# A change to a kernel

A Trainium2 kernel in Tile for eight cores. Each change is traced through the code before it is run; then its result is given, and at the end why.

## The kernel

This version passes the check below.

~~~python
from contextlib import ExitStack
import concourse.bass as bass
from concourse import mybir
from concourse.masks import make_identity
F = mybir.ActivationFunctionType
A = mybir.AluOpType
BF = mybir.dt.bfloat16
F32 = mybir.dt.float32
I32 = mybir.dt.int32
X = mybir.AxisListType.X
ET = mybir.EngineType
PSUM = bass.MemoryType.PSUM
EPS = 1e-5
SAFE = 310.0
def input_shard_spec():
    return {"L0_attn_hidden_states": (("core_a", "core_b", "hbm"), None, None)}
def rsqrt(nc, pool, v, n, name):
    sh = pool.tile([128, n], I32, name=name + "_sh")
    y = pool.tile([128, n], F32, name=name + "_y")
    t = pool.tile([128, n], F32, name=name + "_t")
    nc.vector.tensor_single_scalar(sh[:], v.bitcast(I32), 1, A.arith_shift_right)
    nc.vector.tensor_scalar(y[:].bitcast(I32), sh[:], -1.0, float(0x5F3759DF), A.mult, A.add)
    for _ in range(3):
        nc.vector.tensor_tensor(t[:], y[:], y[:], A.mult)
        nc.vector.scalar_tensor_tensor(t[:], t[:], -0.5, v, A.mult, A.mult)
        nc.vector.scalar_tensor_tensor(y[:], t[:], 1.5, y[:], A.add, A.mult)
    return y
def weave(streams):
    left = [[iter(s), n, 0] for s, n in streams]
    while left:
        one = min(left, key=lambda z: (z[2] + 1) / z[1])
        try:
            next(one[0])
            one[2] += 1
        except StopIteration:
            left.remove(one)
def kernel(tc, ins, outs):
    nc = tc.nc
    x_in = ins["L0_attn_hidden_states"]
    out = outs[0]
    with ExitStack() as es:
        cst = es.enter_context(tc.tile_pool(name="cst", bufs=1))
        wk = es.enter_context(tc.tile_pool(name="wk", bufs=2))
        pp = es.enter_context(tc.tile_pool(name="pp", bufs=1, space=PSUM))
        def ps(tag, bufs, shape, dt=F32):
            return pp.tile(shape, dt, tag=tag, bufs=bufs, name=tag)
        rot = lambda shape, dt=F32: ps("rot", 2, shape, dt)
        sbig = lambda shape, dt=F32: ps("s", 2, shape, dt)
        ctp = lambda shape, dt=F32: ps("ct", 1, shape, dt)
        yp = lambda shape, dt=F32: ps("y", 1, shape, dt)
        x = cst.tile([128, 8, 256], BF, name="x")
        xf = x_in.rearrange("b s h -> (b s) h").rearrange("(t p) h -> p t h", p=128)
        wq = cst.tile([128, 6, 256], BF, name="wq")
        wqv = ins["L0_attn_W_qkv"].rearrange("(t p) h -> p t h", p=128)
        nc.sync.dma_start(out=x[:, 0:4, :], in_=xf[:, 0:4, :])
        nc.scalar.dma_start(out=wq[:], in_=wqv)
        nc.sync.dma_start(out=x[:, 4:8, :], in_=xf[:, 4:8, :])
        wo = cst.tile([128, 2, 256], BF, name="wo")
        nc.scalar.dma_start(out=wo[:], in_=ins["L0_attn_W_out"].rearrange("(t p) h -> p t h", p=128))
        gb = cst.tile([128, 2, 2], BF, name="gb")
        bqp = cst.tile([128, 8], BF, name="bqp")
        bv = cst.tile([128, 2], BF, name="bv")
        rt = cst.tile([128, 2, 8], BF, name="rt")
        bo = cst.tile([1, 256], BF, name="bo")
        nc.vector.memset(bqp[:], 0.0)
        bqv = ins["L0_attn_b_qkv"]
        with nc.allow_non_contiguous_dma(reason="small vectors"):
            nc.gpsimd.dma_start(out=gb[:, 0, :], in_=ins["L0_attn_ln_gamma"].rearrange("(c p) -> p c", p=128))
            nc.gpsimd.dma_start(out=gb[:, 1, :], in_=ins["L0_attn_ln_beta"].rearrange("(c p) -> p c", p=128))
            for g in range(4):
                nc.gpsimd.dma_start(
                    out=bqp[32 * g : 32 * g + 16, :],
                    in_=bqv[0:512].rearrange("(t g d) -> g d t", g=4, d=16)[g],
                )
            nc.sync.dma_start(out=bv[:], in_=bqv[512:768].rearrange("(c p) -> p c", p=128))
            nc.sync.dma_start(out=rt[:], in_=ins["L0_ffn_router_kernel_DE"].rearrange("(c p) e -> p c e", p=128))
        nc.sync.dma_start(out=bo[:], in_=ins["L0_attn_b_out"][None, :])
        wg = cst.tile([128, 8, 2, 512], BF, name="wg")
        wu = cst.tile([128, 8, 2, 512], BF, name="wu")
        wd = cst.tile([128, 8, 4, 256], BF, name="wd")
        for e in range(8):
            nc.sync.dma_start(out=wg[:, e], in_=ins["L0_ffn_kernel_gating_EDF"][e].rearrange("(c p) f -> p c f", p=128))
            nc.sync.dma_start(out=wu[:, e], in_=ins["L0_ffn_kernel_up_EDF"][e].rearrange("(c p) f -> p c f", p=128))
            nc.sync.dma_start(out=wd[:, e], in_=ins["L0_ffn_kernel_down_EFD"][e].rearrange("(c p) f -> p c f", p=128))
        idb = cst.tile([128, 128], BF, name="idb")
        make_identity(nc, idb[:])
        idf = cst.tile([128, 128], F32, name="idf")
        make_identity(nc, idf[:])
        ones = cst.tile([1, 128], BF, name="ones")
        nc.gpsimd.memset(ones[:], 1.0)
        io = cst.tile([128, 1], I32, name="io")
        nc.gpsimd.iota(io[:], pattern=[[0, 1]], base=0, channel_multiplier=1)
        io2 = cst.tile([128, 1], I32, name="io2")
        nc.vector.tensor_single_scalar(io2[:], io[:], 31, A.bitwise_and)
        bko = cst.tile([128, 1], F32, name="bko")
        nc.vector.tensor_scalar(bko[:], io2[:], 16.0, None, A.is_equal)
        grp = cst.tile([128, 1], I32, name="grp")
        nc.vector.tensor_single_scalar(grp[:], io[:], 5, A.arith_shift_right)
        low = cst.tile([128, 1], F32, name="low")
        nc.vector.tensor_scalar(low[:], io2[:], 16.0, None, A.is_lt)
        sel = cst.tile([128, 32], BF, name="sel")
        nc.vector.memset(sel[:], 0.0)
        for g in range(4):
            nc.vector.tensor_scalar(sel[:, g : g + 1], grp[:], float(g), low[:, 0:1], A.is_equal, A.mult)
        gbf = cst.tile([128, 2, 2], F32, name="gbf")
        nc.vector.tensor_copy(gbf[:], gb[:])
        bqf = cst.tile([128, 8], F32, name="bqf")
        nc.vector.tensor_copy(bqf[:], bqp[:])
        rtf = cst.tile([128, 2, 8], F32, name="rtf")
        nc.vector.tensor_copy(rtf[:], rt[:])
        nc.vector.tensor_scalar(bqf[:, 4:8], bqf[:, 4:8], bko[:, 0:1], None, A.add)
        wT = cst.tile([128, 2, 8, 4, 32], BF, name="wT")
        nc.vector.memset(wT[:, :, :, :, 16:32], 0.0)
        wvT = cst.tile([128, 2, 256], BF, name="wvT")
        woT = cst.tile([128, 2, 256], BF, name="woT")
        QT = cst.tile([128, 4, 1024], BF, name="QT")
        KT = cst.tile([128, 4, 1024], BF, name="KT")
        va = cst.tile([128, 8, 16, 32], BF, name="va")
        nc.vector.memset(va[:, :, :, 17:32], 0.0)
        nc.vector.memset(va[:, :, :, 16:17], 1.0)
        for c in range(2):
            p = sbig([128, 6, 128], BF)
            for o in range(6):
                nc.tensor.transpose(p[:, o, :], wq[:, o, 128 * c : 128 * c + 128], idb[:])
            nc.scalar.activation(
                wT[:, c, :, :, 0:16],
                p[:, 0:4, :].rearrange("p o (t g s) -> p (o t) g s", g=4, s=16),
                F.Copy,
            )
            nc.scalar.activation(wvT[:, c, :].rearrange("p (o s) -> p o s", o=2), p[:, 4:6, :], F.Copy)
        st = cst.tile([128, 8, 6], F32, name="st")
        mv = cst.tile([128, 8, 2], F32, name="mv")
        xn = cst.tile([128, 8, 256], BF, name="xn")
        xa = cst.tile([128, 8, 256], F32, name="xa")
        xnT = cst.tile([128, 2, 1024], BF, name="xnT")
        btot = cst.tile([128, 256], F32, name="btot")
        flags = cst.tile([1, 2], I32, name="flags")
        def ln1(b):
            t0 = 4 * b
            for t in range(t0, t0 + 4):
                nc.vector.bn_stats(st[:, t, :], x[:, t, :])
                nc.vector.bn_aggr(mv[:, t, :], st[:, t, :])
            ve = cst.tile([128, 4], F32, name=f"ve{b}")
            nc.vector.tensor_scalar_add(ve[:], mv[:, t0 : t0 + 4, 1], EPS)
            r1 = rsqrt(nc, cst, ve[:], 4, f"r1{b}")
            v2 = cst.tile([128, 4], F32, name=f"v2{b}")
            nc.vector.tensor_tensor(v2[:], r1[:], r1[:], A.mult)
            nc.vector.tensor_tensor(v2[:], v2[:], mv[:, t0 : t0 + 4, 1], A.mult)
            nc.vector.tensor_scalar_add(v2[:], v2[:], EPS)
            r2 = rsqrt(nc, cst, v2[:], 4, f"r2{b}")
            r12 = cst.tile([128, 4], F32, name=f"r12{b}")
            nc.vector.tensor_tensor(r12[:], r1[:], r2[:], A.mult)
            for i in range(4):
                t = t0 + i
                nc.vector.tensor_scalar(xn[:, t, :], x[:, t, :], mv[:, t, 0:1], r12[:, i : i + 1], A.subtract, A.mult)
            return r1
        def xa_of(b, r1):
            for i in range(4):
                t = 4 * b + i
                nc.gpsimd.tensor_scalar(xa[:, t, :], x[:, t, :], mv[:, t, 0:1], r1[:, i : i + 1], A.subtract, A.mult)
                nc.gpsimd.tensor_tensor(xa[:, t, :], xa[:, t, :], btot[:], A.add)
        def qkv(b):
            sl = slice(512 * b, 512 * b + 512)
            for c in range(2):
                p = rot([128, 512], BF)
                for t in range(4):
                    nc.tensor.transpose(p[:, 128 * t : 128 * t + 128], xn[:, 4 * b + t, 128 * c : 128 * c + 128], idb[:])
                nc.scalar.activation(
                    xnT[:, c, sl], p[:], F.Identity, bias=gbf[:, 1, c : c + 1], scale=gbf[:, 0, c : c + 1]
                )
            yield
            nqk = ctp([128, 512]), yp([128, 512])
            for t in range(4):
                for k in range(2):
                    p = rot([128, 512])
                    for c in range(2):
                        nc.tensor.matmul(
                            p[:], wT[:, c, 4 * k + t].rearrange("p g s -> p (g s)"), xnT[:, c, sl], start=(c == 0), stop=(c == 1)
                        )
                    dst = (QT, KT)[k]
                    nc.scalar.activation(dst[:, t, sl], p[:], F.Identity, bias=bqf[:, 4 * k + t : 4 * k + t + 1])
                    sq = wk.tile([128, 512], BF, name="sq")
                    nc.vector.tensor_tensor(sq[:], dst[:, t, sl], dst[:, t, sl], A.mult)
                    nc.tensor.matmul(nqk[k][32 * t : 32 * t + 32, :], sel[:], sq[:], start=True, stop=True, tile_position=(0, 32 * t))
                    yield
            mm = wk.tile([128, 2], F32, name="mm")
            for k in range(2):
                nc.vector.tensor_reduce(mm[:, k : k + 1], nqk[k][:], X, A.max)
            nc.vector.tensor_tensor(mm[:, 0:1], mm[:, 0:1], mm[:, 1:2], A.mult)
            pm = rot([128, 128])
            nc.tensor.transpose(pm[0:1, :], mm[:, 0:1], idf[:])
            m1 = wk.tile([1, 1], F32, name="m1")
            nc.vector.tensor_reduce(m1[:], pm[0:1, :], X, A.max)
            nc.vector.tensor_scalar(flags[:, b : b + 1], m1[:], SAFE * SAFE, None, A.is_gt)
            yield
            for kp in range(2):
                p = rot([128, 2, 256])
                for j in range(2):
                    kt = 2 * kp + j
                    for c in range(2):
                        nc.tensor.matmul(
                            p[:, j, :], xnT[:, c, 512 * b + 128 * kt : 512 * b + 128 * kt + 128], wvT[:, c, :],
                            start=(c == 0), stop=(c == 1), skip_group_check=True,
                        )
                nc.scalar.activation(
                    va[:, 4 * b + 2 * kp : 4 * b + 2 * kp + 2, :, 0:16], p[:].rearrange("p j (h d) -> p j h d", d=16), F.Copy
                )
                yield
        def guard(b):
            sl = slice(512 * b, 512 * b + 512)
            unsafe = nc.values_load(flags[0:1, b : b + 1], engines=[ET.PE, ET.DVE], min_val=0, max_val=1)
            with tc.If(unsafe > 0):
                for qt in range(4):
                    q0 = 512 * b + 128 * qt
                    for t in range(4):
                        nm = wk.tile([128, 128], BF, name="nm")
                        nc.vector.memset(nm[:], 0.0)
                        for g in range(4):
                            p = rot([128, 512])
                            nc.tensor.matmul(
                                p[:], QT[32 * g : 32 * g + 16, t, q0 : q0 + 128], KT[32 * g : 32 * g + 16, t, sl], start=True, stop=True
                            )
                            nc.vector.tensor_reduce(nm[:, 32 * g + 16 : 32 * g + 17], p[:], X, A.max, negate=True)
                        pt = rot([128, 128], BF)
                        nc.tensor.transpose(pt[:], nm[:], idb[:])
                        nc.vector.tensor_tensor(QT[:, t, q0 : q0 + 128], QT[:, t, q0 : q0 + 128], pt[:], A.add)
        x1 = xa
        res = cst.tile([128, 8, 256], BF, name="res")
        st8 = {}
        def attn(i):
            b, q0 = i // 2, 256 * i
            cts = wk.tile([128, 4, 256], BF, name="cts")
            pend = []
            def av():
                ct, t, kp, pts = pend.pop(0)
                for j in range(2):
                    for g in range(4):
                        nc.tensor.matmul(
                            ct[32 * g : 32 * g + 32, t % 2, :],
                            va[:, 4 * b + 2 * kp + j, 4 * t + g, :],
                            pts[g // 2][:, g % 2, j, :],
                            start=(kp == 0 and j == 0 and t % 2 == 0),
                            stop=(kp == 1 and j == 1),
                            skip_group_check=True,
                            tile_position=(0, 32 * g),
                        )
                if t % 2 == 1 and kp == 1:
                    nc.scalar.activation(cts[:, t - 1 : t + 1, :], ct[:], F.Copy)
            ct = None
            for t in range(4):
                for kp in range(2):
                    pts = []
                    for gp in range(2):
                        s = sbig([128, 2, 2, 256])
                        for j in range(2):
                            k0 = 512 * b + 128 * (2 * kp + j)
                            for gg in range(2):
                                g = 2 * gp + gg
                                nc.tensor.matmul(
                                    s[:, gg, j, :], KT[32 * g : 32 * g + 32, t, k0 : k0 + 128],
                                    QT[32 * g : 32 * g + 32, t, q0 : q0 + 256], start=True, stop=True,
                                )
                        pt = wk.tile([128, 2, 2, 256], BF, name="pt", bufs=6)
                        nc.scalar.activation(pt[:], s[:], F.Exp, scale=0.25)
                        pts.append(pt)
                        if gp == 0 and pend:
                            av()
                        yield
                    if t % 2 == 0 and kp == 0:
                        ct = ctp([128, 2, 256])
                    pend.append((ct, t, kp, pts))
            av()
            st8[i] = cts
        def post(i):
            cts = st8.pop(i)
            ctx = wk.tile([128, 2, 16, 16], BF, name="ctx")
            p = rot([128, 2, 16, 32], BF)
            for q in range(2):
                for t in range(4):
                    nc.tensor.transpose(
                        p[:, q, 4 * t : 4 * t + 4, :].rearrange("p h d -> p (h d)"), cts[:, t, 128 * q : 128 * q + 128], idb[:]
                    )
            rc = wk.tile([128, 2, 16], F32, name="rc")
            nc.vector.reciprocal(rc[:], p[:, :, :, 16])
            nc.vector.tensor_tensor(ctx[:], p[:, :, :, 0:16], rc[:].unsqueeze(3).to_broadcast([128, 2, 16, 16]), A.mult)
            yield
            p = rot([128, 2, 2, 128], BF)
            for c in range(2):
                for q in range(2):
                    nc.tensor.transpose(p[:, c, q, :], ctx[:, q, 8 * c : 8 * c + 8, :].rearrange("p h d -> p (h d)"), idb[:])
            cT = wk.tile([128, 2, 2, 128], BF, name="cT")
            nc.vector.tensor_copy(cT[:], p[:])
            yield
            po = rot([128, 2, 256])
            for q in range(2):
                for c in range(2):
                    nc.tensor.matmul(po[:, q, :], cT[:, c, q, :], woT[:, c, :], start=(c == 0), stop=(c == 1), skip_group_check=True)
            tt_ = wk.tile([128, 2, 256], F32, name="tt_")
            nc.vector.tensor_tensor(tt_[:], po[:], xa[:, 2 * i : 2 * i + 2, :], A.add)
            yield
            def stats(src, nm):
                m = wk.tile([128, 2, 2], F32, name=nm + "m")
                s6 = wk.tile([128, 2, 6], F32, name=nm + "s")
                for q in range(2):
                    nc.vector.bn_stats(s6[:, q, :], src[:, q, :])
                    nc.vector.bn_aggr(m[:, q, :], s6[:, q, :])
                v = wk.tile([128, 2], F32, name=nm + "v")
                nc.vector.tensor_scalar_add(v[:], m[:, :, 1], EPS)
                return m, rsqrt(nc, wk, v[:], 2, nm + "r")
            st8["stats"] = stats
            m, r = stats(tt_, "la")
            for q in range(2):
                nc.vector.tensor_scalar(tt_[:, q, :], tt_[:, q, :], m[:, q, 0:1], r[:, q : q + 1], A.subtract, A.mult)
            x1b = x1[:, 2 * i : 2 * i + 2, :]
            nc.vector.tensor_tensor(x1b, tt_[:], x[:, 2 * i : 2 * i + 2, :], A.add)
            yield
            m, r = stats(x1b, "lb")
            xf2 = wk.tile([128, 2, 256], F32, name="xf2", bufs=1)
            for q in range(2):
                nc.vector.tensor_scalar(xf2[:, q, :], x1[:, 2 * i + q, :], m[:, q, 0:1], r[:, q : q + 1], A.subtract, A.mult)
            yield
            p = rot([128, 2, 256])
            for q in range(2):
                for c in range(2):
                    nc.tensor.transpose(p[:, c, 128 * q : 128 * q + 128], xf2[:, q, 128 * c : 128 * c + 128], idf[:])
            xTf = wk.tile([128, 2, 256], F32, name="xTf", bufs=1)
            nc.vector.tensor_copy(xTf[:], p[:])
            xT = wk.tile([128, 2, 256], BF, name="xT")
            nc.scalar.activation(xT[:], p[:], F.Copy)
            yield
            pl = rot([128, 2, 8])
            for q in range(2):
                for c in range(2):
                    nc.tensor.matmul(
                        pl[:, q, :], xTf[:, c, 128 * q : 128 * q + 128], rtf[:, c, :], start=(c == 0), stop=(c == 1), skip_group_check=True
                    )
            lg = wk.tile([128, 2, 8], F32, name="lg")
            nc.vector.tensor_copy(lg[:], pl[:])
            m8 = wk.tile([128, 2, 8], F32, name="m8")
            for q in range(2):
                nc.vector.max(m8[:, q, :], lg[:, q, :])
            yield
            ngl = wk.tile([128, 2, 8], F32, name="ngl")
            nc.vector.tensor_tensor(ngl[:], lg[:], m8[:, :, 0:1].to_broadcast([128, 2, 8]), A.subtract)
            ex = wk.tile([128, 2, 8], F32, name="ex")
            nc.scalar.activation(ex[:], ngl[:], F.Exp)
            dd = wk.tile([128, 2, 2], F32, name="dd")
            nc.vector.tensor_tensor(dd[:, :, 0], m8[:, :, 1], m8[:, :, 0], A.subtract)
            e2 = wk.tile([128, 2], F32, name="e2")
            nc.scalar.activation(e2[:], dd[:, :, 0], F.Exp)
            sm = wk.tile([128, 2], F32, name="sm")
            nc.vector.tensor_reduce(sm[:], ex[:], X, A.add)
            rs = wk.tile([128, 2], F32, name="rs")
            nc.vector.reciprocal(rs[:], sm[:])
            nc.vector.scalar_tensor_tensor(dd[:, :, 1], e2[:], 1.0, rs[:], A.subtract, A.mult)
            ed = wk.tile([128, 2], F32, name="ed")
            nc.scalar.activation(ed[:], dd[:, :, 1], F.Exp)
            yield
            w1 = wk.tile([128, 2, 1], F32, name="w1")
            nc.vector.tensor_scalar(w1[:, :, 0], ed[:], 1.0, 2.0, A.add, A.mult)
            nc.vector.reciprocal(w1[:], w1[:])
            w2 = wk.tile([128, 2, 1], F32, name="w2")
            nc.vector.tensor_scalar(w2[:], w1[:], -1.0, 0.5, A.mult, A.add)
            o1 = wk.tile([128, 2, 8], F32, name="o1")
            o2 = wk.tile([128, 2, 8], F32, name="o2")
            wts = wk.tile([128, 2, 8], BF, name="wts")
            bc = lambda a: a.to_broadcast([128, 2, 8])
            nc.vector.tensor_tensor(o1[:], lg[:], bc(m8[:, :, 0:1]), A.is_equal)
            nc.vector.tensor_tensor(o2[:], lg[:], bc(m8[:, :, 1:2]), A.is_equal)
            nc.vector.tensor_tensor(o1[:], o1[:], bc(w1[:]), A.mult)
            nc.vector.tensor_tensor(o2[:], o2[:], bc(w2[:]), A.mult)
            nc.vector.tensor_tensor(wts[:], o1[:], o2[:], A.add)
            yield
            wbc = wk.tile([128, 8, 256], BF, name="wbc", bufs=1)
            xw = wk.tile([128, 8, 2, 256], BF, name="xw", bufs=1)
            for e2_ in range(4):
                p = rot([128, 2, 256])
                for ee in range(2):
                    e = 2 * e2_ + ee
                    for q in range(2):
                        nc.tensor.matmul(
                            p[:, ee, 128 * q : 128 * q + 128], wts[:, q, e : e + 1].to_broadcast([128, 128]), idb[:], start=True, stop=True
                        )
                nc.scalar.activation(wbc[:, 2 * e2_ : 2 * e2_ + 2, :], p[:], F.Copy)
                for ee in range(2):
                    e = 2 * e2_ + ee
                    nc.gpsimd.tensor_tensor(xw[:, e], xT[:], wbc[:, e : e + 1, :].to_broadcast([128, 2, 256]), A.mult)
                yield
            st8[("f", i)] = (xT, xw)
        def ffn(i):
            xT, xw = st8.pop(("f", i))
            y = yp([128, 2, 256])
            for e in range(8):
                hh = wk.tile([128, 4, 256], BF, name="hh")
                for fp in range(2):
                    pg = rot([128, 2, 256])
                    pu = rot([128, 2, 256])
                    for w, src, p in ((wg, xT[:], pg), (wu, xw[:, e], pu)):
                        for ff in range(2):
                            f = 2 * fp + ff
                            for c in range(2):
                                nc.tensor.matmul(
                                    p[:, ff, :], w[:, e, c, 128 * f : 128 * f + 128], src[:, c, :],
                                    start=(c == 0), stop=(c == 1), skip_group_check=True,
                                )
                    th = wk.tile([128, 2, 256], BF, name="th")
                    nc.scalar.activation(th[:], pg[:], F.Tanh, scale=0.5)
                    a_ = wk.tile([128, 2, 256], BF, name="a_")
                    nc.vector.scalar_tensor_tensor(a_[:], th[:], 1.0, pg[:], A.add, A.mult)
                    nc.vector.tensor_tensor(hh[:, 2 * fp : 2 * fp + 2, :], a_[:], pu[:], A.mult)
                    yield
                for q in range(2):
                    for f in range(4):
                        nc.tensor.matmul(
                            y[:, q, :], hh[:, f, 128 * q : 128 * q + 128], wd[:, e, f, :],
                            start=(e == 0 and q == 0 and f == 0), stop=(e == 7 and f == 3), skip_group_check=True,
                        )
                yield
            m, r = st8["stats"](y, "lc")
            t_ = wk.tile([128, 2, 256], F32, name="yn", bufs=1)
            for q in range(2):
                nc.vector.tensor_scalar(t_[:, q, :], y[:, q, :], m[:, q, 0:1], r[:, q : q + 1], A.subtract, A.mult)
                nc.vector.tensor_tensor(res[:, 2 * i + q, :], t_[:, q, :], x1[:, 2 * i + q, :], A.add)
            yield
        def run(g):
            for _ in g:
                pass
        r1 = ln1(0)
        run(qkv(0))
        for c in range(2):
            p = rot([128, 2, 128], BF)
            for o in range(2):
                nc.tensor.transpose(p[:, o, :], wo[:, o, 128 * c : 128 * c + 128], idb[:])
            nc.vector.tensor_copy(woT[:, c, :].rearrange("p (o s) -> p o s", o=2), p[:])
        guard(0)
        def misc():
            r1b = ln1(1)
            yield
            pb = rot([128, 256])
            for c in range(2):
                nc.tensor.matmul(pb[0:1, :], bv[:, c : c + 1], woT[:, c, :], start=(c == 0), stop=False)
            nc.tensor.matmul(pb[0:1, :], ones[0:1, 0:1], bo[:], start=False, stop=True)
            bt = cst.tile([1, 256], F32, name="bt")
            nc.vector.tensor_copy(bt[:], pb[0:1, :])
            bhi = cst.tile([1, 256], BF, name="bhi")
            nc.vector.tensor_copy(bhi[:], bt[:])
            blo = cst.tile([1, 256], BF, name="blo")
            nc.vector.tensor_tensor(blo[:], bt[:], bhi[:], A.subtract)
            pb2 = rot([128, 256])
            nc.tensor.matmul(pb2[:], ones[:], bhi[:], start=True, stop=False)
            nc.tensor.matmul(pb2[:], ones[:], blo[:], start=False, stop=True)
            nc.vector.tensor_copy(btot[:], pb2[:])
            xa_of(0, r1)
            yield
            yield from qkv(1)
            xa_of(1, r1b)
        every = [cst.tile([128, 8, 512], BF, name=f"every{i}") for i in range(4)]
        of = out.rearrange("b s h -> (b s) h").rearrange("(r i t p) h -> i p r t h", p=128, t=2, i=4)
        def chain(*gs):
            for g in gs:
                yield from g
        with tc.collective(replica_groups=[list(range(8))], shared_outs=[t[:] for t in every], sems=4) as cc:
            incs = []
            def send(i):
                incs.append(
                    cc.remote_dma_broadcast_einops(
                        every[i][:], res[:, 2 * i : 2 * i + 2, :].rearrange("p t h -> p (t h)"),
                        remote_sem=cc.sems[i], repeat="R p f -> S p R f",
                    )
                )
            def recv(i):
                cc.wait_inc(cc.sems[i], incs[i], acquire=[every[i][:]])
                for t in range(2):
                    nc.sync.dma_start(
                        out=of[i, :, :, t, :], in_=every[i][:].rearrange("p r (t h) -> p r t h", h=256)[:, :, t, :]
                    )
            weave([(attn(0), 16), (misc(), 14)])
            run(post(0))
            weave([(attn(1), 16), (ffn(0), 25)])
            send(0)
            run(post(1))
            guard(1)
            weave([(attn(2), 16), (ffn(1), 25)])
            send(1)
            recv(0)
            run(post(2))
            weave([(attn(3), 16), (ffn(2), 25)])
            send(2)
            recv(1)
            run(post(3))
            run(ffn(3))
            send(3)
            recv(2)
            recv(3)
~~~

## The check

Each version is built for the chip and then run in the instruction-level simulator with its race detector on. The run must end, and the outputs must be finite and agree with the reference within bounds. A version can fail by a data race, a semaphore race, a deadlock, NaN or inf, wrong values, a read of memory that it has not written, or a refusal by the build. The simulator fills memory that was never written with NaN and refuses most reads of bytes that still belong to an earlier tile. Tile gives a tile its slot at its first write; tiles of one tag take their slots in the order in which the code first writes them, while other ready work may be reordered; a deadlock over slots is found when the kernel is built. The race detector takes semaphore waits and drains, with what follows from them, as order. Queue order serves between TensorE's matmuls and transposes, except in the row-tile case below; on another engine it does not order a compute instruction's write after an earlier compute instruction's read, whatever the distance. It also counts as data races, when nothing orders them, two engines on one PSUM bank and 32-partition quadrant, reads included; two matmuls from different row tiles of one tiling mode into one bank and quadrant; and two Pool instructions in which different Q7 cores both read or both write the same 16 partitions, the cores being counted from each operand's start partition. A wait on an engine's compute instruction covers its earlier compute instructions. Most reads of SBUF or PSUM bytes last written under another tensor's name are refused, padding included.

## Change 1, to the kernel above

~~~diff
--- before.py
+++ after.py
@@ -20,7 +20,7 @@
     t = pool.tile([128, n], F32, name=name + "_t")
     nc.vector.tensor_single_scalar(sh[:], v.bitcast(I32), 1, A.arith_shift_right)
     nc.vector.tensor_scalar(y[:].bitcast(I32), sh[:], -1.0, float(0x5F3759DF), A.mult, A.add)
-    for _ in range(3):
+    for _ in range(2):
         nc.vector.tensor_tensor(t[:], y[:], y[:], A.mult)
         nc.vector.scalar_tensor_tensor(t[:], t[:], -0.5, v, A.mult, A.mult)
         nc.vector.scalar_tensor_tensor(y[:], t[:], 1.5, y[:], A.add, A.mult)
@@ -44,8 +44,19 @@
         pp = es.enter_context(tc.tile_pool(name="pp", bufs=1, space=PSUM))
         def ps(tag, bufs, shape, dt=F32):
             return pp.tile(shape, dt, tag=tag, bufs=bufs, name=tag)
-        rot = lambda shape, dt=F32: ps("rot", 2, shape, dt)
-        sbig = lambda shape, dt=F32: ps("s", 2, shape, dt)
+        def rot(shape, dt=F32):
+            n = 1
+            for k in shape[1:]:
+                n *= k
+            w = 1024 if dt == F32 else 2048
+            whole = ps("s", 3, [128, w], dt)
+            t = whole[:, 0:n]
+            if len(shape) == 3:
+                t = t.rearrange("p (a b) -> p a b", a=shape[1])
+            elif len(shape) == 4:
+                t = t.rearrange("p (a b c) -> p a b c", a=shape[1], b=shape[2])
+            return t
+        sbig = rot
         ctp = lambda shape, dt=F32: ps("ct", 1, shape, dt)
         yp = lambda shape, dt=F32: ps("y", 1, shape, dt)
         x = cst.tile([128, 8, 256], BF, name="x")
@@ -55,8 +66,14 @@
         nc.sync.dma_start(out=x[:, 0:4, :], in_=xf[:, 0:4, :])
         nc.scalar.dma_start(out=wq[:], in_=wqv)
         nc.sync.dma_start(out=x[:, 4:8, :], in_=xf[:, 4:8, :])
-        wo = cst.tile([128, 2, 256], BF, name="wo")
-        nc.scalar.dma_start(out=wo[:], in_=ins["L0_attn_W_out"].rearrange("(t p) h -> p t h", p=128))
+        idb = cst.tile([128, 128], BF, name="idb")
+        make_identity(nc, idb[:])
+        io = cst.tile([128, 1], I32, name="io")
+        nc.gpsimd.iota(io[:], pattern=[[0, 1]], base=0, channel_multiplier=1)
+        idf = cst.tile([128, 128], F32, name="idf")
+        make_identity(nc, idf[:])
+        ones = cst.tile([1, 128], BF, name="ones")
+        nc.gpsimd.memset(ones[:], 1.0)
         gb = cst.tile([128, 2, 2], BF, name="gb")
         bqp = cst.tile([128, 8], BF, name="bqp")
         bv = cst.tile([128, 2], BF, name="bv")
@@ -65,16 +82,18 @@
         nc.vector.memset(bqp[:], 0.0)
         bqv = ins["L0_attn_b_qkv"]
         with nc.allow_non_contiguous_dma(reason="small vectors"):
-            nc.gpsimd.dma_start(out=gb[:, 0, :], in_=ins["L0_attn_ln_gamma"].rearrange("(c p) -> p c", p=128))
-            nc.gpsimd.dma_start(out=gb[:, 1, :], in_=ins["L0_attn_ln_beta"].rearrange("(c p) -> p c", p=128))
+            nc.scalar.dma_start(out=gb[:, 0, :], in_=ins["L0_attn_ln_gamma"].rearrange("(c p) -> p c", p=128))
+            nc.scalar.dma_start(out=gb[:, 1, :], in_=ins["L0_attn_ln_beta"].rearrange("(c p) -> p c", p=128))
             for g in range(4):
-                nc.gpsimd.dma_start(
+                nc.sync.dma_start(
                     out=bqp[32 * g : 32 * g + 16, :],
                     in_=bqv[0:512].rearrange("(t g d) -> g d t", g=4, d=16)[g],
                 )
-            nc.sync.dma_start(out=bv[:], in_=bqv[512:768].rearrange("(c p) -> p c", p=128))
-            nc.sync.dma_start(out=rt[:], in_=ins["L0_ffn_router_kernel_DE"].rearrange("(c p) e -> p c e", p=128))
-        nc.sync.dma_start(out=bo[:], in_=ins["L0_attn_b_out"][None, :])
+            nc.gpsimd.dma_start(out=bv[:], in_=bqv[512:768].rearrange("(c p) -> p c", p=128))
+            nc.gpsimd.dma_start(out=rt[:], in_=ins["L0_ffn_router_kernel_DE"].rearrange("(c p) e -> p c e", p=128))
+        nc.gpsimd.dma_start(out=bo[:], in_=ins["L0_attn_b_out"][None, :])
+        wo = cst.tile([128, 2, 256], BF, name="wo")
+        nc.sync.dma_start(out=wo[:], in_=ins["L0_attn_W_out"].rearrange("(t p) h -> p t h", p=128))
         wg = cst.tile([128, 8, 2, 512], BF, name="wg")
         wu = cst.tile([128, 8, 2, 512], BF, name="wu")
         wd = cst.tile([128, 8, 4, 256], BF, name="wd")
@@ -82,14 +101,6 @@
             nc.sync.dma_start(out=wg[:, e], in_=ins["L0_ffn_kernel_gating_EDF"][e].rearrange("(c p) f -> p c f", p=128))
             nc.sync.dma_start(out=wu[:, e], in_=ins["L0_ffn_kernel_up_EDF"][e].rearrange("(c p) f -> p c f", p=128))
             nc.sync.dma_start(out=wd[:, e], in_=ins["L0_ffn_kernel_down_EFD"][e].rearrange("(c p) f -> p c f", p=128))
-        idb = cst.tile([128, 128], BF, name="idb")
-        make_identity(nc, idb[:])
-        idf = cst.tile([128, 128], F32, name="idf")
-        make_identity(nc, idf[:])
-        ones = cst.tile([1, 128], BF, name="ones")
-        nc.gpsimd.memset(ones[:], 1.0)
-        io = cst.tile([128, 1], I32, name="io")
-        nc.gpsimd.iota(io[:], pattern=[[0, 1]], base=0, channel_multiplier=1)
         io2 = cst.tile([128, 1], I32, name="io2")
         nc.vector.tensor_single_scalar(io2[:], io[:], 31, A.bitwise_and)
         bko = cst.tile([128, 1], F32, name="bko")
@@ -103,12 +114,12 @@
         for g in range(4):
             nc.vector.tensor_scalar(sel[:, g : g + 1], grp[:], float(g), low[:, 0:1], A.is_equal, A.mult)
         gbf = cst.tile([128, 2, 2], F32, name="gbf")
-        nc.vector.tensor_copy(gbf[:], gb[:])
+        nc.gpsimd.tensor_copy(gbf[:], gb[:])
         bqf = cst.tile([128, 8], F32, name="bqf")
-        nc.vector.tensor_copy(bqf[:], bqp[:])
+        nc.gpsimd.tensor_copy(bqf[:], bqp[:])
         rtf = cst.tile([128, 2, 8], F32, name="rtf")
-        nc.vector.tensor_copy(rtf[:], rt[:])
-        nc.vector.tensor_scalar(bqf[:, 4:8], bqf[:, 4:8], bko[:, 0:1], None, A.add)
+        nc.gpsimd.tensor_copy(rtf[:], rt[:])
+        nc.gpsimd.tensor_scalar(bqf[:, 4:8], bqf[:, 4:8], bko[:, 0:1], None, A.add)
         wT = cst.tile([128, 2, 8, 4, 32], BF, name="wT")
         nc.vector.memset(wT[:, :, :, :, 16:32], 0.0)
         wvT = cst.tile([128, 2, 256], BF, name="wvT")
@@ -116,8 +127,8 @@
         QT = cst.tile([128, 4, 1024], BF, name="QT")
         KT = cst.tile([128, 4, 1024], BF, name="KT")
         va = cst.tile([128, 8, 16, 32], BF, name="va")
-        nc.vector.memset(va[:, :, :, 17:32], 0.0)
-        nc.vector.memset(va[:, :, :, 16:17], 1.0)
+        nc.gpsimd.memset(va[:, :, :, 17:32], 0.0)
+        nc.gpsimd.memset(va[:, :, :, 16:17], 1.0)
         for c in range(2):
             p = sbig([128, 6, 128], BF)
             for o in range(6):
@@ -141,20 +152,15 @@
                 nc.vector.bn_stats(st[:, t, :], x[:, t, :])
                 nc.vector.bn_aggr(mv[:, t, :], st[:, t, :])
             ve = cst.tile([128, 4], F32, name=f"ve{b}")
-            nc.vector.tensor_scalar_add(ve[:], mv[:, t0 : t0 + 4, 1], EPS)
-            r1 = rsqrt(nc, cst, ve[:], 4, f"r1{b}")
-            v2 = cst.tile([128, 4], F32, name=f"v2{b}")
-            nc.vector.tensor_tensor(v2[:], r1[:], r1[:], A.mult)
-            nc.vector.tensor_tensor(v2[:], v2[:], mv[:, t0 : t0 + 4, 1], A.mult)
-            nc.vector.tensor_scalar_add(v2[:], v2[:], EPS)
-            r2 = rsqrt(nc, cst, v2[:], 4, f"r2{b}")
-            r12 = cst.tile([128, 4], F32, name=f"r12{b}")
-            nc.vector.tensor_tensor(r12[:], r1[:], r2[:], A.mult)
+            nc.vector.tensor_scalar(ve[:], mv[:, t0 : t0 + 4, 1], 1.0 + EPS, EPS * EPS, A.mult, A.add)
+            r12 = rsqrt(nc, cst, ve[:], 4, f"r12{b}")
             for i in range(4):
                 t = t0 + i
                 nc.vector.tensor_scalar(xn[:, t, :], x[:, t, :], mv[:, t, 0:1], r12[:, i : i + 1], A.subtract, A.mult)
-            return r1
-        def xa_of(b, r1):
+        def xa_of(b):
+            v1 = cst.tile([128, 4], F32, name=f"v1{b}")
+            nc.vector.tensor_scalar_add(v1[:], mv[:, 4 * b : 4 * b + 4, 1], EPS)
+            r1 = rsqrt(nc, cst, v1[:], 4, f"r1{b}")
             for i in range(4):
                 t = 4 * b + i
                 nc.gpsimd.tensor_scalar(xa[:, t, :], x[:, t, :], mv[:, t, 0:1], r1[:, i : i + 1], A.subtract, A.mult)
@@ -177,10 +183,14 @@
                         nc.tensor.matmul(
                             p[:], wT[:, c, 4 * k + t].rearrange("p g s -> p (g s)"), xnT[:, c, sl], start=(c == 0), stop=(c == 1)
                         )
-                    dst = (QT, KT)[k]
-                    nc.scalar.activation(dst[:, t, sl], p[:], F.Identity, bias=bqf[:, 4 * k + t : 4 * k + t + 1])
                     sq = wk.tile([128, 512], BF, name="sq")
-                    nc.vector.tensor_tensor(sq[:], dst[:, t, sl], dst[:, t, sl], A.mult)
+                    bias = bqf[:, 4 * k + t : 4 * k + t + 1]
+                    if k == 0:
+                        nc.scalar.activation(QT[:, t, sl], p[:], F.Identity, bias=bias)
+                        nc.vector.tensor_tensor(sq[:], QT[:, t, sl], QT[:, t, sl], A.mult)
+                    else:
+                        nc.vector.tensor_scalar_add(KT[:, t, sl], p[:], bias)
+                        nc.scalar.activation(sq[:], p[:], F.Square, bias=bias)
                     nc.tensor.matmul(nqk[k][32 * t : 32 * t + 32, :], sel[:], sq[:], start=True, stop=True, tile_position=(0, 32 * t))
                     yield
             mm = wk.tile([128, 2], F32, name="mm")
@@ -325,7 +335,7 @@
                     nc.tensor.transpose(p[:, c, 128 * q : 128 * q + 128], xf2[:, q, 128 * c : 128 * c + 128], idf[:])
             xTf = wk.tile([128, 2, 256], F32, name="xTf", bufs=1)
             nc.vector.tensor_copy(xTf[:], p[:])
-            xT = wk.tile([128, 2, 256], BF, name="xT")
+            xT = wk.tile([128, 2, 256], BF, name="xT", bufs=4)
             nc.scalar.activation(xT[:], p[:], F.Copy)
             yield
             pl = rot([128, 2, 8])
@@ -363,7 +373,7 @@
             nc.vector.tensor_scalar(w2[:], w1[:], -1.0, 0.5, A.mult, A.add)
             o1 = wk.tile([128, 2, 8], F32, name="o1")
             o2 = wk.tile([128, 2, 8], F32, name="o2")
-            wts = wk.tile([128, 2, 8], BF, name="wts")
+            wts = wk.tile([128, 2, 8], BF, name="wts", bufs=4)
             bc = lambda a: a.to_broadcast([128, 2, 8])
             nc.vector.tensor_tensor(o1[:], lg[:], bc(m8[:, :, 0:1]), A.is_equal)
             nc.vector.tensor_tensor(o2[:], lg[:], bc(m8[:, :, 1:2]), A.is_equal)
@@ -371,31 +381,33 @@
             nc.vector.tensor_tensor(o2[:], o2[:], bc(w2[:]), A.mult)
             nc.vector.tensor_tensor(wts[:], o1[:], o2[:], A.add)
             yield
-            wbc = wk.tile([128, 8, 256], BF, name="wbc", bufs=1)
-            xw = wk.tile([128, 8, 2, 256], BF, name="xw", bufs=1)
-            for e2_ in range(4):
+            st8[("f", i)] = (xT, wts)
+        def ffn(i):
+            xT, wts = st8.pop(("f", i))
+            y = yp([128, 2, 256])
+            xw = {}
+            def weigh(e2):
                 p = rot([128, 2, 256])
                 for ee in range(2):
-                    e = 2 * e2_ + ee
+                    e = 2 * e2 + ee
                     for q in range(2):
                         nc.tensor.matmul(
                             p[:, ee, 128 * q : 128 * q + 128], wts[:, q, e : e + 1].to_broadcast([128, 128]), idb[:], start=True, stop=True
                         )
-                nc.scalar.activation(wbc[:, 2 * e2_ : 2 * e2_ + 2, :], p[:], F.Copy)
+                wbc = wk.tile([128, 2, 256], BF, name="wbc")
+                nc.scalar.activation(wbc[:], p[:], F.Copy)
                 for ee in range(2):
-                    e = 2 * e2_ + ee
-                    nc.gpsimd.tensor_tensor(xw[:, e], xT[:], wbc[:, e : e + 1, :].to_broadcast([128, 2, 256]), A.mult)
-                yield
-            st8[("f", i)] = (xT, xw)
-        def ffn(i):
-            xT, xw = st8.pop(("f", i))
-            y = yp([128, 2, 256])
+                    xw[2 * e2 + ee] = w = wk.tile([128, 2, 256], BF, name="xw", bufs=4)
+                    nc.gpsimd.tensor_tensor(w[:], xT[:], wbc[:, ee : ee + 1, :].to_broadcast([128, 2, 256]), A.mult)
+            weigh(0)
             for e in range(8):
+                if e % 2 == 0 and e < 6:
+                    weigh(e // 2 + 1)
                 hh = wk.tile([128, 4, 256], BF, name="hh")
                 for fp in range(2):
-                    pg = rot([128, 2, 256])
-                    pu = rot([128, 2, 256])
-                    for w, src, p in ((wg, xT[:], pg), (wu, xw[:, e], pu)):
+                    pgu = rot([128, 2, 2, 256])
+                    pg, pu = pgu[:, 0], pgu[:, 1]
+                    for w, src, p in ((wg, xT[:], pg), (wu, xw[e], pu)):
                         for ff in range(2):
                             f = 2 * fp + ff
                             for c in range(2):
@@ -425,7 +437,7 @@
         def run(g):
             for _ in g:
                 pass
-        r1 = ln1(0)
+        ln1(0)
         run(qkv(0))
         for c in range(2):
             p = rot([128, 2, 128], BF)
@@ -434,7 +446,7 @@
             nc.vector.tensor_copy(woT[:, c, :].rearrange("p (o s) -> p o s", o=2), p[:])
         guard(0)
         def misc():
-            r1b = ln1(1)
+            ln1(1)
             yield
             pb = rot([128, 256])
             for c in range(2):
@@ -450,10 +462,10 @@
             nc.tensor.matmul(pb2[:], ones[:], bhi[:], start=True, stop=False)
             nc.tensor.matmul(pb2[:], ones[:], blo[:], start=False, stop=True)
             nc.vector.tensor_copy(btot[:], pb2[:])
-            xa_of(0, r1)
+            xa_of(0)
             yield
             yield from qkv(1)
-            xa_of(1, r1b)
+            xa_of(1)
         every = [cst.tile([128, 8, 512], BF, name=f"every{i}") for i in range(4)]
         of = out.rearrange("b s h -> (b s) h").rearrange("(r i t p) h -> i p r t h", p=128, t=2, i=4)
         def chain(*gs):
@@ -475,19 +487,19 @@
                         out=of[i, :, :, t, :], in_=every[i][:].rearrange("p r (t h) -> p r t h", h=256)[:, :, t, :]
                     )
             weave([(attn(0), 16), (misc(), 14)])
-            run(post(0))
-            weave([(attn(1), 16), (ffn(0), 25)])
+            guard(1)
+            weave([(attn(1), 16), (post(0), 9)])
+            weave([(attn(2), 16), (post(1), 9)])
+            weave([(attn(3), 16), (post(2), 9)])
+            run(post(3))
+            run(ffn(0))
             send(0)
-            run(post(1))
-            guard(1)
-            weave([(attn(2), 16), (ffn(1), 25)])
+            run(ffn(1))
             send(1)
             recv(0)
-            run(post(2))
-            weave([(attn(3), 16), (ffn(2), 25)])
+            run(ffn(2))
             send(2)
             recv(1)
-            run(post(3))
             run(ffn(3))
             send(3)
             recv(2)
~~~

### Trace

1. Hunks in order.
   - `rsqrt` runs 2 Newton trips, not 3.
   - `rot` and `sbig` become one function: tag "s", 3 bufs, whole tile `[128, w]`, returning a reshaped slice.
   - Identity, iota and ones move up. `gb` loads go to the scalar queue, `bqp` and `wo` to sync, `bv`, `rt` and `bo` to gpsimd.
   - `gbf`, `bqf`, `rtf` and the `va` memsets move to Pool.
   - `ln1` uses one rsqrt, and `xa_of` makes its own `r1`.
   - `qkv` for k=1 writes `KT` on VectorE and `sq` on ScalarE.
   - `xT` and `wts` get 4 bufs. The weighting moves into `ffn` as `weigh`, with `xw` bufs=4 and `wbc` bufs=2. `pg` and `pu` become halves of `pgu`.
   - Main order: `guard(1)` early, posts woven with the next attention, all ffns at the end.

2. PSUM space. `w` is 1024 fp32 or 2048 bf16, so 4096 bytes, two banks, in every "s" tile. Three slots take 6 banks, "ct" 1, "y" 1: 8 of 8. It fits exactly.

3. Shapes through `rot`. `[128,512]` gives n=512 and a 2-D slice; `[128,2,16,32]` BF gives n=1024 (2 KiB, one bank); `[128,6,128]` BF gives 768; `[128,2,2,256]` fp32 gives 1024, with index 1 stepping 512 fp32, one bank each. Does any matmul straddle a bank? `s[:, gg, j, :]` lies in bank gg, `pg` in the first bank, `pu` in the second. None does. Reads cover only written columns: `pb[0:1, :]` and `pm[0:1, :]` read the row that was written, and the `ctx` transposes fill 4·32=128 columns for each t. Unused slot bytes are never read.

4. Row tiles. In `attn`, g=2gp+gg, and row tile 32g writes bank gg, so two row tiles of one s tile use different banks. A slot's next tile waits for the reader of the earlier one, an engine wait. In `guard` each g takes its own `rot` tile. No two row tiles meet in a bank unordered.

5. Two engines on one bank. For k=1, `nc.vector.tensor_scalar_add(KT..., p[:], bias)` and `nc.scalar.activation(sq[:], p[:], F.Square, bias=bias)` both read one bank. The Trainium skill says ScalarE-read with VectorE-read on one bank and quadrant collides. Both go through one tile `p`, and Tile serializes any same-bank pair of engines within a tensor. In `ffn`, VectorE's first op needs `th`, so it follows the Tanh read of `pg`; TensorE may write `pu` meanwhile, in the other bank. Ordered.

6. Values of the k=1 branch. `bias` includes the +1 at partition 16 of each group, so `KT` keeps its ones row. `sq` is the square of the unrounded value, and `sel` masks the upper 16 rows. `flags` moves only by rounding. A `[128,1]` fp32 scalar and a PSUM input are legal for VectorE and ScalarE.

7. Shared slots: can `attn(0)` woven with `misc()` deadlock? The weave runs attn step a at key a/16 and misc step m at m/14.
   - attn writes its first ct at step 3 (av), then at 5, 7 and 9; `cts` at step 9 frees it.
   - misc's p loop is steps 4 to 11. Its `nqk[0]` needs ct at key 4/14=0.286, between attn 4 (0.25) and attn 5 (0.3125), so it is blocked until attn 9 (0.5625).
   - Before attn 9 come misc 4, 5, 6 and 7 (0.5): p0 to p3. p0's reader is the QT activation: freed. p1: `KT` and `sq1`; `nqk[1]` uses the free "y", so `sq1` is freed. p2: freed by QT; `sq2` takes that slot.
   - `sq` has 2 bufs, now held by `sq0` and `sq2`, both waiting for ct. p3's Square therefore waits and p3 holds one "s" slot.
   - Two slots remain. attn 8 and 9 get theirs and evacuate into `pt`; av and `cts` at step 9 run, ct is freed, `nqk[0]` proceeds.

8. The reverse wait. attn's second ct is first written at step 11 (0.6875) and must wait for the reduction at misc 12 (0.857). In that span attn 11, 12 and 13 (0.8125) take "s" tiles. Do their exps find `pt` slots? Steps 9 to 14 need six, and `pt` has bufs=6, so each evacuates. misc 8 to 11 get slots; their `sq` drain through `nqk`. Misc 12 also takes `pm`. No cycle forms.

9. Later weaves. `post` has 9 yields, matching the 9. It holds one "s" tile at a time, with readers that depend on no later attention work. `cts` has 2 bufs: `attn(2)` needs `cts0`'s slot, freed by `post(0)` one weave earlier. The same holds for `attn(3)` and `post(1)`.

10. Four posts precede any `ffn`. `xT` and `wts` are alive for i=0..3, with bufs=4 each: enough. `xTf` and `xf2` die within a post. `st8[("f", i)]` is set before each pop, and `st8["stats"]` exists by then.

11. `ffn` trips. `weigh(0)` makes xw0 and xw1; e=0 calls `weigh(1)` for xw2 and xw3: four slots full. e=2 calls `weigh(2)`, needing the slots of xw0 and xw1, whose matmuls were written at e=0 and 1. e=4 makes xw6 and xw7 likewise; e=6 calls none, and all eight keys exist. `wbc` rotates over 2, freed by Pool multiplies coded earlier. The inner `w` of `weigh` is its own scope. "y": `ffn(i+1)` waits for VectorE's read of the old y, which needs no "s" slot.

12. LayerNorm algebra. The old product is 1/sqrt(v·(var/v+eps)) with v=var+eps, that is 1/sqrt(var·(1+eps)+eps²). The new line computes `mv * (1.0 + EPS) + EPS*EPS`: the same. Two Newton trips take about 3.4e-2 to 1.8e-3 to 5e-6 relative, far under bf16. A router near tie could flip only on a gap of that order.

13. Pool operands. `gbf`, `bqf`, `rtf` and the `va` memsets are SBUF and start at partition 0 over 128 partitions, so each core keeps its partitions. `xw` is SBUF too. Pool touches no PSUM.

14. Queue moves. HWDGE cannot cast. `bqp` comes from the same tensor that `bv` loaded into BF on sync before, so no cast. Is `gb` of another dtype? Its source dtype is not printed; the other weights loaded into BF uncast, which suggests bf16. A small doubt stays. `bqp`'s memset and the loads share a tile and are ordered.

15. `guard(1)` follows `misc`, where `flags[:, 1]`, `QT` and `KT` of batch 1 are written, and precedes `attn(2)`, the first attention to read those columns of `QT` and `KT`. `xa_of(1)` precedes `post(2)`. `send(i)` follows `ffn(i)`, and each `recv(i)` follows its send. SBUF falls: 12 KiB of old `xw`/`wbc` against 6 KiB, plus 2 KiB for `xT`.

16. Weighing. The riskiest new access is the shared "s" ring under the ct wait of step 7. It is closed by only p3 being held before `cts` frees ct at attn step 9. The double read of `p` is closed by tracking within one tile. Residual doubts are the dtype of gamma and beta and a router tie. The forecast is a pass.

Verdict before the run: it passes the check (chance of passing: 83 in 100).

### Result

The version passed the check.

## Why change 1 passed

A near version deadlocked:

~~~text
concourse.bass_interp.DeadlockException: Deadlock detected!
Tile xT_2078 (needed by I-2079, InstActivation from kernel.py::339) is waiting for a slot of tag 'xT' (without tag= or offset=, a tile's tag is its name) of pool 'wk' (bufs=2); all of that tag's slots are held by xT_1412, xT_1745.
Tile s_2401 (needed by I-2402, InstMatmult from kernel.py::391) is waiting for a slot of tag 's' (without tag= or offset=, a tile's tag is its name) of pool 'pp' (bufs=3); all of that tag's slots are held by s_2071, s_2344, s_2393.
[cut]
~~~

From that version to this one (the hunks that bear on the fault; 2 others are left out):

~~~diff
--- before.py
+++ after.py
@@ -336,5 +336,5 @@
             xTf = wk.tile([128, 2, 256], F32, name="xTf", bufs=1)
             nc.vector.tensor_copy(xTf[:], p[:])
-            xT = wk.tile([128, 2, 256], BF, name="xT")
+            xT = wk.tile([128, 2, 256], BF, name="xT", bufs=4)
             nc.scalar.activation(xT[:], p[:], F.Copy)
             yield
@@ -374,5 +374,5 @@
             o1 = wk.tile([128, 2, 8], F32, name="o1")
             o2 = wk.tile([128, 2, 8], F32, name="o2")
-            wts = wk.tile([128, 2, 8], BF, name="wts")
+            wts = wk.tile([128, 2, 8], BF, name="wts", bufs=4)
             bc = lambda a: a.to_broadcast([128, 2, 8])
             nc.vector.tensor_tensor(o1[:], lg[:], bc(m8[:, :, 0:1]), A.is_equal)
@@ -382,29 +382,31 @@
             nc.vector.tensor_tensor(wts[:], o1[:], o2[:], A.add)
             yield
-            wbc = wk.tile([128, 8, 256], BF, name="wbc", bufs=1)
-            xw = wk.tile([128, 8, 2, 256], BF, name="xw", bufs=2)
-            for e2_ in range(4):
+            st8[("f", i)] = (xT, wts)
+        def ffn(i):
+            xT, wts = st8.pop(("f", i))
+            y = yp([128, 2, 256])
+            xw = {}
+            def weigh(e2):
                 p = rot([128, 2, 256])
                 for ee in range(2):
-                    e = 2 * e2_ + ee
+                    e = 2 * e2 + ee
                     for q in range(2):
                         nc.tensor.matmul(
                             p[:, ee, 128 * q : 128 * q + 128], wts[:, q, e : e + 1].to_broadcast([128, 128]), idb[:], start=True, stop=True
                         )
-                nc.scalar.activation(wbc[:, 2 * e2_ : 2 * e2_ + 2, :], p[:], F.Copy)
+                wbc = wk.tile([128, 2, 256], BF, name="wbc")
+                nc.scalar.activation(wbc[:], p[:], F.Copy)
                 for ee in range(2):
-                    e = 2 * e2_ + ee
-                    nc.gpsimd.tensor_tensor(xw[:, e], xT[:], wbc[:, e : e + 1, :].to_broadcast([128, 2, 256]), A.mult)
-                yield
-            st8[("f", i)] = (xT, xw)
-        def ffn(i):
-            xT, xw = st8.pop(("f", i))
-            y = yp([128, 2, 256])
+                    xw[2 * e2 + ee] = w = wk.tile([128, 2, 256], BF, name="xw", bufs=4)
+                    nc.gpsimd.tensor_tensor(w[:], xT[:], wbc[:, ee : ee + 1, :].to_broadcast([128, 2, 256]), A.mult)
+            weigh(0)
             for e in range(8):
+                if e % 2 == 0 and e < 6:
+                    weigh(e // 2 + 1)
                 hh = wk.tile([128, 4, 256], BF, name="hh")
                 for fp in range(2):
                     pgu = rot([128, 2, 2, 256])
                     pg, pu = pgu[:, 0], pgu[:, 1]
-                    for w, src, p in ((wg, xT[:], pg), (wu, xw[:, e], pu)):
+                    for w, src, p in ((wg, xT[:], pg), (wu, xw[e], pu)):
                         for ff in range(2):
                             f = 2 * fp + ff
~~~

The weak place is the new order: all four `post` calls are coded before `run(ffn(0))`. Each leaves `st8[("f", i)] = (xT, wts)`, whose last readers sit in `ffn(i)`, so four `xT` and four `wts` are alive at once. `name="xT", bufs=4` and `name="wts", bufs=4` hold exactly four. `xw` and `wbc` are now made inside `ffn`, so no `post` leaves them pending.

In the near version `xT` had the pool's two slots. The message shows `xT_2078` waiting while `xT_1412` and `xT_1745` hold both, likely the tiles of `post(2)`, `post(0)` and `post(1)`. `ffn(0)` would free the first, but it needs "s" tiles, and the task's rule gives a tag's slots in code order. `s_2071`, likely the tile that the blocked Copy into `xT_2078` must read, keeps a slot; all three are held and `s_2401` waits. Line 391 of the near version is the weighting matmul inside `post`, so `ffn(0)`, coded after it, cannot be reached.

`xw` with `bufs=2` filled in `post` had the same shortage; the printed part of the message does not name it, and that it alone would deadlock was not run. `wts` with two slots was not short there, because the weighting matmuls that read it sat in the same `post`; four are alive at once only now that `weigh` reads it in `ffn`. The build found the cycle, so nothing reached a chip. The original kernel was protected by running each `ffn(i)` before `post(i + 1)`.

The trace in hindsight. The forecast was right. Step 10 decided it: "`xT` and `wts` are alive for i=0..3, with bufs=4 each", supported by step 11's count of `xw`. Step 16 ranked the ct wait of step 7 as riskiest, while the near run broke at step 10's place.

Step 8 is false in "Steps 9 to 14 need six": the reduction is misc 12 at 12/14 = 0.857, and attn 14 comes at 14/16 = 0.875, so only steps 9 to 13 precede it, five tiles. Its conclusion holds.

Step 14 guessed gamma's and beta's dtype; the pass settles that, and step 12's router doubt for these inputs.

To carry over. When consumers are moved behind several producers, count how many tiles of each handed-over tag are alive before the first consumer is coded, and compare that with its `bufs`; check also whether the consumer must queue for a shared PSUM tag behind the blocked producer.
